# Windowed attention and top-2 mixture-of-experts layer with layer norms

A Trainium2 kernel in raw Bass, and a series of changes to it. Each change is traced through the code, then its result is given.

The kernel runs a transformer layer in three phases: an attention and routing pipeline over groups of four token tiles, an expert loop over 71 blocks of 256 queued tokens, and an output phase that adds the expert results and normalizes 16 groups. Each engine has its own block with its own unrolled and `Fori` steps, and a step handles different groups at fixed distances `t - k`. Tiles such as `on`, `l_mv`, `l_ve`, `l_rs` and `l_nb` are rings of `RING` slots, while `l_st` has a single slot. Order between engines comes from semaphores: producers raise counts, and consumers and later writers of a slot wait for a count that a helper such as `done`, `upto` or `ring_count` gives. Routed tokens pass through `queue_dram` and `back_dram` between the phases.

## The inputs

The reference program's inputs, by name, type and shape:

~~~text
L0_attn_input_feature: float32 [32, 256, 128]
L0_attn_Wq: float32 [128, 128]
L0_attn_bq: float32 [128]
L0_attn_Wk: float32 [128, 128]
L0_attn_bk: float32 [128]
L0_attn_Wv: float32 [128, 128]
L0_attn_bv: float32 [128]
L0_attn_Wfb: float32 [256, 128]
L0_attn_bfb: float32 [128]
L0_attn_Wo: float32 [128, 128]
L0_attn_bo: float32 [128]
L0_attn_g1: float32 [128]
L0_attn_b1: float32 [128]
L0_attn_g2: float32 [128]
L0_attn_b2: float32 [128]
L0_ffn_gate_w: float32 [8, 128]
L0_ffn_w1: float32 [8, 128, 128]
L0_ffn_w2: float32 [8, 128, 128]
L0_ffn_w3: float32 [8, 128, 128]
L0_ffn_w1s: float32 [1, 128, 128]
L0_ffn_w2s: float32 [1, 128, 128]
L0_ffn_w3s: float32 [1, 128, 128]
~~~

## The kernel

This version passes the check below. Parts that the changes do not touch are left out, as marked.

~~~python
from contextlib import ExitStack
import numpy as np
import concourse.bass as bass
from concourse import mybir
ALU = mybir.AluOpType
ACT = mybir.ActivationFunctionType
AX = mybir.AxisListType
F32 = mybir.dt.float32
BF16 = mybir.dt.bfloat16
U32 = mybir.dt.uint32
I32 = mybir.dt.int32
P = 128
D = 128
HEADS = 16
HS = D // HEADS
NB, T = 32, 256
C = NB * T // P
W = 3
G = 4
NG = C // G + 1
E = 8
TOPK = 2
RING = 4
BS = 2 * P
CAP = NB * T + BS
NULL = E * CAP
BLOCKS = TOPK * NB * T // BS + E - 1
ROW = D + 4
SCORE, FIRST, WHERE = D, D + 2, D + 3
NOWHERE = 1 << 20
RING3 = 8
NG4 = C // G
EPS_ATTN, EPS_OUT = 1e-6, 1e-5
EXP_LN = "natural_log_exp_and_others"
K_IDENT, K_TRI, K_ONES = 0, 128, 256
K_MASKL, K_MASKR = 384, 385
K_IOTA, K_EBASE, K_HALF = 386, 394, 402
K_EPS = 414
K_BEFORE = 426
K_BLOCK, K_START = 490, 490 + BLOCKS
K_PART = 490 + 2 * BLOCKS
K_ALL = K_PART + 3
W_QKV, W_FB, W_O, W_GATE, W_LN, W_ALL = 0, 3 * D, 5 * D, 6 * D, 6 * D + E, 6 * D + E + 4
# ... lines 44 to 60 left out
def pack(inputs):
    att = {n: np.asarray(inputs["L0_attn_" + n]) for n in
           ("Wq", "Wk", "Wv", "Wfb", "Wo", "g1", "b1", "g2", "b2", "bq", "bk", "bv", "bfb", "bo")}
    ffn = {n: np.asarray(inputs["L0_ffn_" + n]) for n in ("gate_w", "w1", "w3", "w2", "w1s", "w3s", "w2s")}
    columns = [constants(), att["Wq"], att["Wk"], att["Wv"], att["Wfb"][:D], att["Wfb"][D:], att["Wo"],
               ffn["gate_w"].T, *(att[n][:, None] for n in ("g1", "b1", "g2", "b2"))]
    biases = np.concatenate([att[n] for n in ("bq", "bk", "bv", "bfb", "bo")])[None]
    experts = np.stack([np.concatenate([ffn[n], ffn[n + "s"]]).transpose(1, 0, 2) for n in ("w1", "w3", "w2")], 1)
    return {"packed": np.concatenate(columns, 1), "biases": biases, "experts": experts}
def wait(eng, sem, count):
    if not (isinstance(count, int) and count <= 0):
        eng.wait_ge(sem, count)
def build(nc, a, test=None):
    with ExitStack() as ctx:
        def sb(name, shape, dt=F32):
            return ctx.enter_context(nc.sbuf_tensor(name, shape, dt))
        def psum(name, shape):
            return ctx.enter_context(nc.psum_tensor(name, shape, F32))
        def sem(name):
            return ctx.enter_context(nc.semaphore(name))
        def sems(name, n):
            return [sem(f"{name}{i}") for i in range(n)]
# ... lines 83 to 241 left out
        def steps(eng, body, ring, lo, hi, last):
            for t in range(lo):
                body(t, t % ring)
            with eng.Fori(lo // ring, hi // ring) as m:
                for r in range(lo % ring, lo % ring + ring):
                    body(m * ring + r, r % ring)
            for t in range(hi, last):
                body(t, t % ring)
        def pipeline(eng, body, last, lo=2 * RING + 1):
            steps(eng, body, RING, lo, NG - 1 + lo % RING, last)
        def over_blocks(eng, body, last):
            steps(eng, body, RING3, RING3, C, last)
        def over_output(eng, body, last):
            steps(eng, body, RING, 2 * RING, NG4, last)
        def has(b, count=BLOCKS):
            return not isinstance(b, int) or 0 <= b < count
        def upto(b, count=BLOCKS):
            return min(b, count - 1) + 1 if isinstance(b, int) else b + 1
        def ring_count(b, rb, ring, each):
            return (b - rb) * (each // ring) + each if not isinstance(b, int) or b >= 0 else 0
        def runs(g, first=0):
            return not isinstance(g, int) or first <= g < NG
        def done(g, first=0):
            return min(g, NG - 1) + 1 - first if isinstance(g, int) else g + (1 - first)
        TABLE = 18
        HUB = NG - 1 + 6 + 1
        def hub(t):
            return min(t, HUB - 1) + 1 if isinstance(t, int) else t + 1
        def slot_count(g, rg, each=16):
            return (g - rg) * (each // RING) + (each if rg >= 1 else 0) if not isinstance(g, int) or g >= 1 else 0
        def tokens(c):
            return x1[:, c] if isinstance(c, int) else x1[:, bass.ds(c, 1)].rearrange("p o d -> p (o d)")
        def in_count(g, rg):
            return (g - rg) * (16 // RING) + 16
        def apart(eng, count):
            if not isinstance(count, int):
                eng.to_reg(count)
                eng.wait_ge(s_init, 1)
        @block.sync
        def _(sp):
            def load_in(g, r):
# ... lines 283 to 291 left out
                else:
                    sp.dma_start(xin[:, r], x_in[:, bass.ds(g * (G * D) - 2 * D, G * D)]).then_inc(s_xin[r], 16)
            sp.dma_start(bias_row[:], a["biases"].to_broadcast([3, 5 * D])).then_inc(s_bias, 16)
            sp.dma_start(packed[:], a["packed"]).then_inc(s_w, 16)
            for g in range(RING):
                load_in(g, g)
            sp.dma_start(wall[:], a["experts"]).then_inc(s_wx, 16)
            def body(t, r):
                g = t
                if runs(g) and not (isinstance(g, int) and g < RING):
                    wait(sp, s_xh, done(g - RING))
                    load_in(g, r)
                g, rg = t - 3, (r - 3) % RING
                if runs(g, 1):
                    wait(sp, s_r3, done(g - RING, 1))
                    sp.dma_start(xres[:, rg], x_in[:, bass.ds(g * (G * D) - G * D, G * D)]).then_inc(s_xres[rg], 16)
                g, rg = t - 7, (r - 7) % RING
                if runs(g, 1):
                    wait(sp, s_x1, done(g, 1))
                    sp.dma_start(x1[:, bass.ds(g * G - G, G)], x1g[:, rg, :, 0:D]).then_inc(s_x1st[rg], 16)
# ... lines 312 to 314 left out
            sp.dma_start(pad_rows, pad[:]).then_inc(s_padded, 16)
            sp.wait_ge(s_tab, 2)
            for e in range(E):
                at = sp.value_load(pad_at[0:1, e:e + 1], min_val=e * CAP, max_val=e * CAP + NB * T)
                sp.dma_start(queue_dram[bass.ds(at, BS), :].rearrange("(p u) w -> p u w", u=2), pad[:]).then_inc(s_padded, 16)
            sp.wait_ge(s_padded, 16 * (E + 1))
            for i in range(RING):
                sp.wait_ge(s_queue[i], 16 * TOPK * G * (C // G // RING))
            sp.wait_ge(s_tab, TABLE)
            for i in range(RING):
                sp.wait_ge(s_x1st[i], 16 * (C // G // RING))
            def fetch(b, rb):
                if not has(b):
                    return
                if has(b, C):
                    wait(sp, s_sh, upto(b - RING3))
                    sp.dma_start(xc[:, rb], tokens(b)).then_inc(s_xc[rb], 16)
                wait(sp, s_xsc, upto(b - RING3))
                wait(sp, s_where, upto(b - RING3))
                row = sp.value_load(b_row[0:1, bass.ds(b, 1)], min_val=0, max_val=NULL)
                sp.dma_start(xs[:, rb], queue_dram[bass.ds(row, BS), :].rearrange("(p u) w -> p u w", u=2)).then_inc(s_xs[rb], 16)
            over_blocks(sp, fetch, BLOCKS)
            for rb in range(RING3):
                sp.wait_ge(s_back[rb], 32 * ((BLOCKS - 1 - rb) // RING3 + 1))
            def body(t, r):
                if has(t, NG4):
                    wait(sp, s_ysum, upto(t - RING, NG4))
                    sp.dma_start(yb[:, r], back_in[:, bass.ds(t * (G * TOPK * D), G * TOPK * D)]).then_inc(s_yb[r], 16)
                g, rg = t - 5, (r - 5) % RING
                if has(g, NG4):
                    sp.wait_ge(s_on, upto(g, NG4))
                    sp.dma_start(out[:, bass.ds(g * (G * D), G * D)], on[:, rg]).then_inc(s_out[rg], 16)
            over_output(sp, body, NG4 + 5)
            for r in range(RING):
                sp.wait_ge(s_out[r], 16 * (NG4 // RING))
        @block.gpsimd
        def _(pool):
            pool.iota(place_i[:], pattern=[[TOPK, C]], base=0, channel_multiplier=TOPK * C).then_inc(s_init, 1)
            pool.memset(at[:, 1], 0.0).then_inc(s_init, 1)
            pool.memset(kv[:, 0:2], 0.0).then_inc(s_init, 1)
            pool.memset(x1g[:, :, :, D:ROW], 0.0).then_inc(s_init, 1)
            pool.memset(xT[:, RING - 1], 0.0).then_inc(s_init, 1)
            pool.memset(ln_mv[:], 1.0).then_inc(s_init, 1)
            pool.memset(carry[:, 0], 0.0).then_inc(s_init, 1)
            pool.memset(pad[:, :, 0:WHERE], 0.0).then_inc(s_padding, 1)
            pool.memset(pad[:, :, WHERE:ROW], float(NOWHERE)).then_inc(s_padding, 1)
            def scatter(g, rg, i0, i1):
                if not runs(g, 1):
                    return
                apart(pool, done(g, 1))
                pool.wait_ge(s_slot, done(g, 1))
                pool.wait_ge(s_meta, done(g, 1))
                for i in range(i0, i1):
                    for k in range(TOPK):
                        pool.indirect_dma_start(queue_dram, bass.IndirectOffsetOnAxis(ap=slot[:, rg % 2, i, k:k + 1], axis=0),
                                                x1g[:, rg, i], None).then_inc(s_queue[rg], 16)
            def body(t, r):
                g = t - 3
                if runs(g):
                    rg = (r - 3) % RING
                    pool.wait_ge(s_prob, done(g))
                    wait(pool, s_atmm, done(g - 1))
                    for j in range(2):
                        ins = pool.tensor_tensor(
                            pv[:, j].rearrange("p g (h d) -> p g h d", h=HEADS),
                            kv[:, G * rg + j:G * rg + j + G, 1].rearrange("p g (h d) -> p g h d", h=HEADS),
                            prob[:, :, j].unsqueeze(3).to_broadcast([P, G, HEADS, HS]), ALU.mult)
                    ins.then_inc(s_pv0, 1)
                scatter(t - 8, (r - 8) % RING, 0, 2)
                g = t - 5
                if runs(g, 1):
                    rg = (r - 5) % RING
                    pool.wait_ge(s_gz, done(g, 1))
                    pool.wait_ge(s_xres[rg], slot_count(g, rg))
                    wait(pool, s_x1, done(g - 2, 1))
                    pool.tensor_tensor(r3[:, rg % 2], gz[:, rg % 2], xres[:, rg], ALU.add).then_inc(s_r3, 1)
                scatter(t - 8, (r - 8) % RING, 2, 4)
            pipeline(pool, body, NG + 8)
            def give_back(t, r):
                b, rb = t - 2, (r - 2) % RING3
                if has(b):
                    apart(pool, upto(b))
                    pool.wait_ge(s_ys, upto(b))
                    pool.wait_ge(s_where, upto(b))
                    for u in range(2):
                        pool.indirect_dma_start(back_dram, bass.IndirectOffsetOnAxis(ap=where[:, rb, u:u + 1], axis=0),
                                                ys[:, rb % RING, u], None, bounds_check=NB * T * TOPK - 1,
                                                oob_is_err=False).then_inc(s_back[rb], 16)
            over_blocks(pool, give_back, BLOCKS + 2)
            def body(t, r):
                if has(t, NG4):
                    pool.wait_ge(s_yb[r], ring_count(t, r, RING, 16))
                    wait(pool, s_o, upto(t - 2, NG4))
                    pool.tensor_tensor(ysum[:, r % 2], yb[:, r, :, 0], yb[:, r, :, 1], ALU.add).then_inc(s_ysum, 1)
                g, rg = t - 1, (r - 1) % RING
                if has(g, NG4):
                    pool.wait_ge(s_lve, upto(g, NG4))
                    wait(pool, s_on, upto(g - RING, NG4))
                    pool.tensor_tensor(l_rs[:, rg], l_ve[:, rg], minus_half[:, 0:G], ALU.pow).then_inc(s_lrs, 1)
            over_output(pool, body, NG4 + 1)
        @block.vector
        def _(dve):
            dve.wait_ge(s_bias, 16)
            dve.tensor_copy(bias_part[:, 0], bias_row[:]).then_inc(s_bpart, 1)
            dve.wait_ge(s_bpart, 1)
            dve.tensor_tensor(bias_rest[:, 0], bias_row[:], bias_part[:, 0], ALU.subtract).then_inc(s_bpart, 1)
            dve.wait_ge(s_bpart, 2)
            dve.tensor_copy(bias_part[:, 1], bias_rest[:, 0]).then_inc(s_bpart, 1)
            dve.wait_ge(s_bpart, 3)
            dve.tensor_tensor(bias_rest[:, 1], bias_rest[:, 0], bias_part[:, 1], ALU.subtract).then_inc(s_bpart, 1)
            dve.wait_ge(s_bpart, 4)
            dve.tensor_copy(bias_part[:, 2], bias_rest[:, 1]).then_inc(s_bpart, 1)
            dve.wait_ge(s_w, 16)
            dve.wait_ge(s_bpart, 5)
            dve.tensor_scalar(bias_some[:, 0], bias_part[:, 0], kst[0:3, K_PART:K_PART + 1], None, ALU.mult).then_inc(s_bpart, 1)
# ... lines 430 to 435 left out
            dve.tensor_copy(tri[:], kst[:, K_TRI:K_TRI + P]).then_inc(s_const, 1)
            dve.tensor_copy(ones[:], kst[:, K_ONES:K_ONES + P]).then_inc(s_const, 1)
            dve.wait_ge(s_init, 7)
            dve.tensor_copy(place[:], place_i[:]).then_inc(s_const, 1)
            dve.wait_ge(s_const, 4)
            def products(g, rg):
                dve.wait_ge(s_qmm, done(g))
                dve.wait_ge(s_kv, done(g))
                k0 = kv[:, G * rg:G * rg + G, 0]
                window = bass.AP(k0.tensor, k0.offset, [list(k0.ap[0]), [2 * D, G], [2 * D, W], [1, D]])
                dve.tensor_tensor(prod[:], ps_q[:].unsqueeze(2).to_broadcast([P, G, W, D]), window,
                                  ALU.mult).then_inc(s_prod, 1)
            def scores(g):
                dve.wait_ge(s_prod, done(g))
                dve.tensor_reduce(sc[:], prod[:].rearrange("p g w (h d) -> p (g w h) d", h=HEADS),
                                  AX.X, ALU.add).then_inc(s_sc, 1)
                if isinstance(g, int) and g in (0, NG - 1):
                    dve.wait_ge(s_sc, done(g))
                    i, m = (2, mask_l) if g == 0 else (3, mask_r)
                    dve.tensor_scalar(sc[:, i], sc[:, i], m, None, ALU.mult).then_inc(s_msk, 1)
                    dve.wait_ge(s_msk, 1 if g == 0 else 2)
            def highest(g):
                if not isinstance(g, int) or 0 < g < NG - 1:
                    dve.wait_ge(s_sc, done(g))
                dve.tensor_reduce(smax[:], sc[:].rearrange("p g w h -> p g h w"), AX.X, ALU.max).then_inc(s_max, 1)
            def excess(g):
                dve.wait_ge(s_max, done(g))
                dve.tensor_tensor(dif[:], sc[:], smax[:].unsqueeze(2).to_broadcast([P, G, W, HEADS]),
                                  ALU.subtract).then_inc(s_dif, 1)
            def gate_best(h):
                apart(dve, done(h, 1))
                dve.wait_ge(s_logit, done(h, 1))
                for i in range(G):
                    ins = dve.max(top8[:, i], ps_s[:, 0, i])
                ins.then_inc(s_top, 1)
            def gate_which(h):
                apart(dve, done(h, 1))
                dve.wait_ge(s_top, done(h, 1))
                for i in range(G):
                    ins = dve.max_index(top8i[:, i], top8[:, i], ps_s[:, 0, i])
                ins.then_inc(s_topi, 1)
                wait(dve, s_gex, done(h - 1, 1))
                dve.tensor_tensor(gdif[:], top8[:], top8[:, :, 0:1].to_broadcast([P, G, E]), ALU.subtract).then_inc(s_gdif, 1)
            def gate_hot(h):
                dve.wait_ge(s_topi, done(h, 1))
                dve.tensor_tensor(hot[:], iota_e.unsqueeze(1).unsqueeze(1).to_broadcast([P, G, TOPK, E]),
                                  top8i[:, :, 0:TOPK].unsqueeze(3).to_broadcast([P, G, TOPK, E]),
                                  ALU.is_equal).then_inc(s_hot, 1)
            def gate_chosen(h):
                dve.wait_ge(s_hot, done(h, 1))
                wait(dve, s_pos, done(h - 1, 1))
                dve.tensor_tensor(chosen[:], hot[:, :, 0], hot[:, :, 1], ALU.add).then_inc(s_chosen, 1)
            def gate_count(h):
                dve.wait_ge(s_chosen, done(h, 1))
                dve.tensor_reduce(csum[:], chosen[:].rearrange("p g e -> p e g"), AX.X, ALU.add).then_inc(s_csum, 1)
            def gate_carry(h, rh):
                dve.wait_ge(s_csum, done(h, 1))
                dve.tensor_tensor(carry[:, rh % 2], carry[:, 1 - rh % 2], csum[:], ALU.add).then_inc(s_carry, 1)
            def gate_sum(h):
                dve.wait_ge(s_gex, done(h, 1))
                dve.tensor_reduce(gsum[:], gex[:], AX.X, ALU.add).then_inc(s_gsum, 1)
            def gate_labels(h, rh):
                dve.tensor_copy(x1g[:, rh, :, WHERE], place[:, bass.ds(h * G - G, G)])
                dve.tensor_copy(x1g[:, rh, :, FIRST], top8i[:, :, 0])
            def gate_recip(h):
                dve.wait_ge(s_gsum, done(h, 1))
                dve.reciprocal(grec[:], gsum[:]).then_inc(s_grec, 1)
            def gate_scores(h, rh):
                dve.wait_ge(s_grec, done(h, 1))
                dve.tensor_tensor(x1g[:, rh, :, SCORE:SCORE + TOPK], gex[:, :, 0:TOPK],
                                  grec[:].unsqueeze(2).to_broadcast([P, G, TOPK]), ALU.mult).then_inc(s_meta, 1)
            def gate_places(h):
                dve.wait_ge(s_pos, done(h, 1))
                dve.tensor_tensor(qpos[:], ps_s[:, 1], ebase.unsqueeze(1).to_broadcast([P, G, E]), ALU.add).then_inc(s_qpos, 1)
            def gate_hot_places(h):
                dve.wait_ge(s_qpos, done(h, 1))
                dve.tensor_tensor(hpos[:], hot[:], qpos[:].unsqueeze(2).to_broadcast([P, G, TOPK, E]), ALU.mult).then_inc(s_hpos, 1)
            def gate_slots(h, rh):
                dve.wait_ge(s_hpos, done(h, 1))
                wait(dve, s_queue[(rh - 2) % RING], slot_count(h - 2, (rh - 2) % RING, 16 * TOPK * G))
                with nc.allow_low_precision(reason="a whole number below 2 ** 24 among zeros"):
                    dve.tensor_reduce(slot[:, rh % 2], hpos[:], AX.X, ALU.add).then_inc(s_slot, 1)
            def soft_sum(g):
                dve.wait_ge(s_exp, done(g))
                dve.tensor_reduce(den[:], ex[:].rearrange("p g w h -> p g h w"), AX.X, ALU.add).then_inc(s_den, 1)
            def soft_recip(g):
                dve.wait_ge(s_den, done(g))
                dve.reciprocal(rden[:], den[:]).then_inc(s_rden, 1)
            def soft_prob(g):
                dve.wait_ge(s_rden, done(g))
                wait(dve, s_pv0, done(g - 1))
                dve.tensor_tensor(prob[:], ex[:], rden[:].unsqueeze(2).to_broadcast([P, G, W, HEADS]),
                                  ALU.mult).then_inc(s_prob, 1)
            def weigh(g, rg):
                dve.wait_ge(s_prob, done(g))
                wait(dve, s_atmm, done(g - 1))
                dve.tensor_tensor(pv[:, 2].rearrange("p g (h d) -> p g h d", h=HEADS),
                                  kv[:, G * rg + 2:G * rg + 2 + G, 1].rearrange("p g (h d) -> p g h d", h=HEADS),
                                  prob[:, :, 2].unsqueeze(3).to_broadcast([P, G, HEADS, HS]), ALU.mult).then_inc(s_pv, 1)
            def spread(kind, src):
                for i in range(G):
                    ins = dve.bn_stats(ln_st[:, kind, i], src[:, i])
                return ins
            def norms(t, r):
# ... lines 540 to 566 left out
                if parts != [2]:
                    ins.then_inc(s_bn, 1)
                if 2 in parts:
                    apart(dve, done(t - 6, 1))
# ... lines 571 to 574 left out
                for kind in parts:
                    for i in range(G):
                        ins = dve.bn_aggr(ln_mv[:, r2, kind, i], ln_st[:, kind, i])
                ins.then_inc(s_agg, 1)
                dve.wait_ge(s_agg, hub(t))
                wait(dve, s_rs, hub(t - 2) if not isinstance(t, int) or t >= 2 else 0)
                dve.tensor_tensor(ln_ve[:, r2], ln_mv[:, r2, :, :, 1], eps3.rearrange("p (k g) -> p k g", k=3),
                                  ALU.add).then_inc(s_ve, 1)
            def body(t, r):
                norms(t, r)
                g, rg, h, rh = t - 2, (r - 2) % RING, t - 7, (r - 7) % RING
                soft, gate = runs(g), runs(h, 1)
                if soft:
                    products(g, rg)
                if not isinstance(t, int) or t < HUB:
                    dve.wait_ge(s_rs, hub(t))
                    wait(dve, s_xh, done(t - 2))
                    wait(dve, s_yh, done(t - 6, 1))
                    wait(dve, s_x1, done(t - 8, 1))
                    dve.scalar_tensor_tensor(ln_nb[:, r % 2], ln_mv[:, r % 2, :, :, 0], -1.0, ln_rs[:, r % 2],
                                             ALU.mult, ALU.mult).then_inc(s_nb, 1)
                if soft:
                    scores(g)
                    highest(g)
                    excess(g)
                if gate:
                    gate_best(h)
                    gate_which(h)
                    gate_hot(h)
                    gate_labels(h, rh)
                    gate_chosen(h)
                if runs(t - 5, 1):
                    apart(dve, done(t - 5, 1))
                    dve.wait_ge(s_r3, done(t - 5, 1))
                    spread(2, r3[:, (r - 5) % 2]).then_inc(s_obn, 1)
                if soft:
                    soft_sum(g)
                if gate:
                    gate_count(h)
                if soft:
                    soft_recip(g)
                if gate:
                    gate_carry(h, rh)
                    gate_sum(h)
                if soft:
                    soft_prob(g)
                if gate:
                    gate_recip(h)
                    gate_scores(h, rh)
                if soft:
                    weigh(g, rg)
            pipeline(dve, body, NG + 8)
            dve.wait_ge(s_count, 1)
            dve.tensor_copy(n_e[:], ps_s_bank[:, 0, 0:E]).then_inc(s_tab, 1)
            tab = [1]
            def table(instruction, *args, **kw):
                dve.wait_ge(s_tab, tab[0])
                instruction(*args, **kw).then_inc(s_tab, 1)
                tab[0] += 1
            def row(first, n):
                return kst[:, first:first + n]
            def each_e(ap):
                return ap.unsqueeze(1).to_broadcast([P, BLOCKS, E])
            def each_b(ap):
                return ap.unsqueeze(2).to_broadcast([P, BLOCKS, E])
# ... lines 640 to 673 left out
            def body(t, r):
                q = r % 2
                if has(t + 2):
                    weights_of(t + 2, (r + 2) % RING3)
                b = t
                if has(b):
                    dve.wait_ge(s_xst, upto(b))
                    wait(dve, s_hmm, upto(b - 2))
                    n = 3 if has(b, C) else 2
                    dve.tensor_copy(xsT[:, q, 0:n], ps_x[q][:, 0:n]).then_inc(s_xsT, 1)
                b, rb = t - 1, (r - 1) % RING3
                if has(b):
                    dve.wait_ge(s_silu, upto(b))
                    wait(dve, s_omm, upto(b - RING))
                    n = 3 if has(b, C) else 2
                    dve.tensor_tensor(hid[:, rb % RING, 0:n], silu[:, rb % 2, 0:n], ps_h3[rb % 2][:, 0:n], ALU.mult).then_inc(s_hid, 1)
                b, rb = t - 2, (r - 2) % RING3
                if has(b, C):
                    dve.wait_ge(s_ys, upto(b))
                    col = tokens(b)
                    dve.tensor_tensor(col, col, ps_o[rb % 2][:, 2], ALU.add).then_inc(s_sh, 1)
            weights_of(0, 0)
            weights_of(1, 1)
            over_blocks(dve, body, BLOCKS + 2)
            dve.wait_ge(s_sh, C)
            def body(t, r):
                if has(t, NG4):
                    at = t * G
                    o = x1[:, bass.ds(at, G)]
                    dve.wait_ge(s_ysum, upto(t, NG4))
                    dve.tensor_tensor(o, o, ysum[:, r % 2], ALU.add).then_inc(s_o, 1)
                    apart(dve, upto(t, NG4))
                    dve.wait_ge(s_o, upto(t, NG4))
                    for i in range(G):
                        ins = dve.bn_stats(l_st[:, i], tokens(at + i))
                    ins.then_inc(s_lst, 1)
                    apart(dve, upto(t, NG4))
                    dve.wait_ge(s_lst, upto(t, NG4))
                    for i in range(G):
                        ins = dve.bn_aggr(l_mv[:, r, i], l_st[:, i])
                    ins.then_inc(s_lmv, 1)
                    dve.wait_ge(s_lmv, upto(t, NG4))
                    dve.tensor_tensor(l_ve[:, r], l_mv[:, r, :, 1], eps3[:, 2 * G:3 * G], ALU.add).then_inc(s_lve, 1)
                g, rg = t - 2, (r - 2) % RING
                if has(g, NG4):
                    dve.wait_ge(s_lrs, upto(g, NG4))
                    wait(dve, s_on, upto(g - RING, NG4))
                    dve.scalar_tensor_tensor(l_nb[:, rg], l_mv[:, rg, :, 0], -1.0, l_rs[:, rg], ALU.mult, ALU.mult).then_inc(s_lnb, 1)
            over_output(dve, body, NG4 + 2)
        @block.scalar
        def _(act):
            act.wait_ge(s_w, 16)
            act.wait_ge(s_init, 7)
            act.preload_act_table_set(EXP_LN)
            def inverse_roots(t, r):
                act.wait_ge(s_ve, hub(t))
                act.activation(ln_log[:], ln_ve[:, r % 2], ACT.Ln).then_inc(s_log, 1)
                act.wait_ge(s_log, hub(t))
                wait(act, s_nb, hub(t - 2) if not isinstance(t, int) or t >= 2 else 0)
                act.activation(ln_rs[:, r % 2], ln_log[:], ACT.Exp, scale=-0.5).then_inc(s_rs, 1)
            def body(t, r):
                l2 = (r - 1) % 2
                g = t - 3
                if runs(g):
# ... lines 738 to 746 left out
                if runs(g):
                    act.wait_ge(s_nb, hub(t - 1))
                    wait(act, s_xt, done(g - 2))
                    for i in range(G):
                        ins = act.activation(xh[:, rg % 2, i], xin[:, rg, i], ACT.Identity,
                                             bias=ln_nb[:, l2, 0, i:i + 1], scale=ln_rs[:, l2, 0, i:i + 1])
                    ins.then_inc(s_xh, 1)
                g, rg = t - 7, (r - 7) % RING
                if runs(g, 1):
# ... lines 756 to 758 left out
                    for i in range(G):
                        ins = act.activation(x1g[:, rg, i, 0:D], r3[:, rg % 2, i], ACT.Identity,
                                             bias=ln_nb[:, l2, 2, i:i + 1], scale=ln_rs[:, l2, 2, i:i + 1])
                    ins.then_inc(s_x1, 1)
                if isinstance(t, int) and t < RING:
                    inverse_roots(t, r)
                g, rg = t - 5, (r - 5) % RING
# ... lines 766 to 788 left out
                if runs(g):
                    act.wait_ge(s_atmm, done(g))
                    wait(act, s_y, done(g - 1, 1))
                    act.activation(at[:, rg % 2], ps_t1[:], ACT.Identity).then_inc(s_at, 1)
                g, rg = t - 4, (r - 4) % RING
                if runs(g, 1):
                    act.wait_ge(s_nb, hub(t))
                    wait(act, s_yt, done(g - 2, 1))
                    for i in range(G):
                        ins = act.activation(yh[:, rg % 2, i], ps_y[:, i], ACT.Identity,
                                             bias=ln_nb[:, r % 2, 1, i:i + 1], scale=ln_rs[:, r % 2, 1, i:i + 1])
                    ins.then_inc(s_yh, 1)
                g, rg = t - 1, (r - 1) % RING
                if runs(g):
# ... lines 803 to 805 left out
                    at0 = 2 + G * rg
                    if isinstance(g, int) and g == 0:
                        act.activation(kv[:, at0:at0 + 2], ps_kv[:, 0:2], ACT.Identity, scale=mask_l)
                        act.activation(kv[:, at0 + 2:at0 + 4], ps_kv[:, 2:4], ACT.Identity).then_inc(s_kv, 1)
                    elif isinstance(g, int) and g == NG - 1:
                        act.activation(kv[:, at0:at0 + 2], ps_kv[:, 0:2], ACT.Identity)
                        act.activation(kv[:, at0 + 2:at0 + 4], ps_kv[:, 2:4], ACT.Identity, scale=mask_r).then_inc(s_kv, 1)
                    else:
                        ins = act.activation(kv[:, at0:at0 + G], ps_kv[:], ACT.Identity)
                        if rg == RING - 1:
                            ins = act.activation(kv[:, 0:2], ps_kv[:, 2:4], ACT.Identity)
                        ins.then_inc(s_kv, 1)
            pipeline(act, body, NG + 8)
            act.wait_ge(s_wx, 16)
            act.wait_ge(s_tab, TABLE)
            def scale(b, rb):
                if has(b):
                    act.wait_ge(s_xscore, upto(b))
                    wait(act, s_xst, upto(b - 2))
                    for u in range(2):
                        ins = act.activation(xsc[:, rb % 2, u], xs[:, rb, u, 0:D], ACT.Identity, scale=xscore[:, rb % RING, u:u + 1])
                    ins.then_inc(s_xsc, 1)
            def body(t, r):
                scale(t + 1, (r + 1) % RING3)
                b, rb = t, r
                if has(b):
                    wait(act, s_omm, upto(b - RING))
                    e = act.value_load(b_expert[0:1, bass.ds(b, 1)], min_val=0, max_val=E - 1)
                    act.activation(wst[:, rb % RING], wall[:, :, bass.ds(e, 1)].rearrange("p w o d -> p w (o d)"),
                                   ACT.Identity).then_inc(s_wst, 1)
                b, rb = t - 1, (r - 1) % RING3
                if has(b):
                    act.wait_ge(s_hmm, upto(b))
                    wait(act, s_hid, upto(b - 2))
                    n = 3 if has(b, C) else 2
                    act.activation(silu[:, rb % 2, 0:n], ps_h1[rb % 2][:, 0:n],
                                   ACT.Silu).then_inc(s_silu, 1)
                b, rb = t - 2, (r - 2) % RING3
                if has(b):
                    act.wait_ge(s_omm, upto(b))
                    wait(act, s_back[(rb - RING) % RING3], ring_count(b - RING, (rb - RING) % RING3, RING3, 32))
                    act.activation(ys[:, rb % RING], ps_o[rb % 2][:, 0:2], ACT.Identity).then_inc(s_ys, 1)
            scale(0, 0)
            over_blocks(act, body, BLOCKS + 2)
            def body(t, r):
                g, rg = t - 2, (r - 2) % RING
                if has(g, NG4):
                    act.wait_ge(s_lnb, upto(g, NG4))
                    wait(act, s_out[rg], ring_count(g - RING, rg, RING, 16))
                    for i in range(G):
                        ins = act.activation(on[:, rg, i], tokens(g * G + i), ACT.Identity,
                                             bias=l_nb[:, rg, i:i + 1], scale=l_rs[:, rg, i:i + 1])
                    ins.then_inc(s_on, 1)
            over_output(act, body, NG4 + 2)
        @block.tensor
        def _(pe):
            ones3 = ones[0:3, :]
            def bias(out, part, width, copies):
                row = bias3[:, part * D:part * D + width].unsqueeze(1).to_broadcast([3, copies, width])
                pe.matmul(out, ones3, row, start=True, stop=False, skip_group_check=True)
            def add(out, lhsT, rhs, stop):
                return pe.matmul(out, lhsT, rhs, start=False, stop=stop, skip_group_check=True)
            pe.wait_ge(s_w, 16)
            pe.wait_ge(s_const, 3)
            pe.wait_ge(s_init, 7)
            def body(t, r):
                g, rg = t - 4, (r - 4) % RING
                if runs(g, 1):
                    pe.wait_ge(s_at, done(g))
                    wait(pe, s_yh, done(g - 1, 1))
                    rp = (rg - 1) % RING
                    bias(ps_y[:], 3, D, G)
                    for i in range(G):
                        add(ps_y[:, i], xT[:, rp, i + 2] if i < 2 else xT[:, rg, i - 2], ident, False)
                        add(ps_y[:, i], at[:, rp % 2, i + 2] if i < 2 else at[:, rg % 2, i - 2], wfb[:, 0], False)
                        mm = add(ps_y[:, i], at[:, rg % 2, i], wfb[:, 1], True)
                    mm.then_inc(s_y, 1)
                g, rg = t - 5, (r - 5) % RING
                if runs(g, 1):
                    pe.wait_ge(s_yh, done(g, 1))
                    wait(pe, s_gz, done(g - 1, 1))
# ... lines 887 to 889 left out
                g, rg = t - 8, (r - 8) % RING
                if runs(g, 1):
                    pe.wait_ge(s_chosen, done(g, 1))
                    wait(pe, s_carry, done(g - 1, 1))
                    pe.matmul(ps_s[:, 1], tri[:], chosen[:], start=True, stop=False, skip_group_check=True)
                    for i in range(G - 1):
                        add(ps_s[:, 1, i + 1:G], ones[:], chosen[:, i:i + 1].to_broadcast([P, G - 1 - i, E]), False)
                    add(ps_s[:, 1], ones[:], carry[:, 1 - rg % 2].unsqueeze(1).to_broadcast([P, G, E]), True).then_inc(s_pos, 1)
                g, rg = t - 1, (r - 1) % RING
                if runs(g):
                    pe.wait_ge(s_xh, done(g))
                    wait(pe, s_x1T, done(t - 8, 1))
                    for i in range(G):
                        mm = pe.transpose(ps_t0[:, i], xh[:, rg % 2, i], ident)
                    mm.then_inc(s_xt, 1)
                g, rg = t - 5, (r - 5) % RING
                if runs(g, 1):
                    pe.wait_ge(s_yT, done(g, 1))
                    bias(ps_z[:], 4, D, G)
                    for i in range(G):
                        mm = add(ps_z[:, i], yT[:, rg % 2, i], wo, True)
                    mm.then_inc(s_z, 1)
                g, rg = t - 7, (r - 7) % RING
                if runs(g, 1):
                    pe.wait_ge(s_x1, done(g, 1))
                    wait(pe, s_xT, done(t - 1))
                    for i in range(G):
                        mm = pe.transpose(ps_t0[:, i], x1g[:, rg, i, 0:D], ident)
                    mm.then_inc(s_x1t, 1)
                g, rg = t - 3, (r - 3) % RING
                if runs(g):
# ... lines 921 to 928 left out
                if runs(g):
                    pe.wait_ge(s_xT, done(g))
                    wait(pe, s_kv, done(g - 1))
                    for h in range(2):
                        bias(ps_kv[:, 2 * h:2 * h + 2].rearrange("p g k d -> p g (k d)"), 1, 2 * D, 2)
                        for i in range(2 * h, 2 * h + 2):
                            mm = add(ps_kv[:, i].rearrange("p k d -> p (k d)"), xT[:, rg, i], wqkv[:, D:3 * D], True)
                    mm.then_inc(s_kvmm, 1)
                g, rg = t - 7, (r - 7) % RING
                if runs(g, 1):
                    pe.wait_ge(s_x1T, done(g, 1))
                    wait(pe, s_qpos, done(g - 1, 1))
                    for i in range(G):
                        mm = pe.matmul(ps_s[:, 0, i], x1T[:, rg % 2, i], gate_t, start=True, stop=True, skip_group_check=True)
                    mm.then_inc(s_logit, 1)
                g, rg = t - 1, (r - 1) % RING
                if runs(g):
                    wait(pe, s_prod, done(g - 1))
                    bias(ps_q[:], 0, D, G)
                    for i in range(G):
                        mm = add(ps_q[:, i], xT[:, (rg - 1) % RING, G - 1] if i == 0 else xT[:, rg, i - 1], wqkv[:, 0:D], True)
                    mm.then_inc(s_qmm, 1)
            pipeline(pe, body, NG + 8)
            pe.wait_ge(s_carry, NG - 1)
            pe.wait_ge(s_hpos, NG - 1)
            pe.matmul(ps_s_bank[:, 0, 0:E], ones[:], carry[:, (NG - 1) % 2], start=True, stop=True).then_inc(s_count, 1)
            pe.wait_ge(s_wx, 16)
            pe.wait_ge(s_tab, 1)
            def body(t, r):
                b, rb = t, r
                if has(b):
                    pe.wait_ge(s_xsc, upto(b))
                    wait(pe, s_xsT, upto(b - 2))
                    for u in range(2):
                        mm = pe.transpose(ps_x[rb % 2][:, u], xsc[:, rb % 2, u], ident)
                    if has(b, C):
                        pe.wait_ge(s_xc[rb], ring_count(b, rb, RING3, 16))
                        mm = pe.transpose(ps_x[rb % 2][:, 2], xc[:, rb], ident)
                    mm.then_inc(s_xst, 1)
                b, rb = t - 1, (r - 1) % RING3
                if has(b):
                    q = rb % 2
                    pe.wait_ge(s_xsT, upto(b))
                    pe.wait_ge(s_wst, upto(b))
                    wait(pe, s_hid, upto(b - 2))
                    h1 = ps_h1[q]
                    for w, ps in ((0, h1), (1, ps_h3[q])):
                        mm = pe.matmul(ps[:, 0:2], wst[:, rb % RING, w], xsT[:, q, 0:2], start=True, stop=True)
                        if has(b, C):
                            mm = pe.matmul(ps[:, 2], wsh[:, w], xsT[:, q, 2], start=True, stop=True)
                    mm.then_inc(s_hmm, 1)
                b, rb = t - 2, (r - 2) % RING3
                if has(b):
                    pe.wait_ge(s_hid, upto(b))
                    wait(pe, s_ys, upto(b - 2))
                    wait(pe, s_sh, upto(b - 2, C))
                    for u in range(2):
                        mm = pe.matmul(ps_o[rb % 2][:, u], hid[:, rb % RING, u], wst[:, rb % RING, 2], start=True, stop=True)
                    if has(b, C):
                        mm = pe.matmul(ps_o[rb % 2][:, 2], hid[:, rb % RING, 2], wsh[:, 2], start=True, stop=True)
                    mm.then_inc(s_omm, 1)
            over_blocks(pe, body, BLOCKS + 2)
def kernel(**inputs):
# ... lines 992 to 996 left out
    for name, value in {x: inputs[x], **pack(inputs)}.items():
        value = np.ascontiguousarray(value)
        arrays[f"in_{name}"] = value
        a[name] = nc.dram_tensor(f"in_{name}", value.shape, mybir.dt.from_np(value.dtype), kind="ExternalInput").ap()
    a["queue_dram"] = nc.dram_tensor("queue_dram", (NULL + BS, ROW), F32).ap()
    a["back_dram"] = nc.dram_tensor("back_dram", (NB * T * TOPK, D), F32).ap()
    a["out"] = nc.dram_tensor("out_0", (NB, T, D), F32, kind="ExternalOutput").ap()
# ... lines 1004 to 1006 left out
~~~

## The check

Each version is built for the chip and then run in the instruction-level simulator with its race detector on. The run must end, and the outputs must be finite and agree with the reference within bounds. A version can fail by a data race (a PSUM bank conflict among them), a semaphore race, a deadlock, NaN or inf, wrong values, a read of memory that it has not written, or a refusal by the build. The simulator fills memory that was never written with NaN and refuses most reads of bytes that still belong to an earlier tile.

## Change 1, to the kernel above

This one passes the check and is taken as given; a later change starts from it.

~~~diff
--- before.py
+++ after.py
@@ -865,6 +865,9 @@
                 pe.matmul(out, ones3, row, start=True, stop=False, skip_group_check=True)
             def add(out, lhsT, rhs, stop):
                 return pe.matmul(out, lhsT, rhs, start=False, stop=stop, skip_group_check=True)
+            def keep_warm(products):
+                for _ in range(products):
+                    pe.matmul(ps_s_bank[:], ones[:], ones[:].unsqueeze(1).to_broadcast([P, G, P]), start=True, stop=True)
             pe.wait_ge(s_w, 16)
             pe.wait_ge(s_const, 3)
             pe.wait_ge(s_init, 7)
~~~

## Change 2, to the kernel above

~~~diff
--- before.py
+++ after.py
@@ -719,7 +719,15 @@
                     dve.wait_ge(s_lrs, upto(g, NG4))
                     wait(dve, s_on, upto(g - RING, NG4))
                     dve.scalar_tensor_tensor(l_nb[:, rg], l_mv[:, rg, :, 0], -1.0, l_rs[:, rg], ALU.mult, ALU.mult).then_inc(s_lnb, 1)
-            over_output(dve, body, NG4 + 2)
+                g, rg = t - 1, (r - 1) % RING
+                if has(g, NG4):
+                    apart(dve, upto(g, NG4))
+                    dve.wait_ge(s_lst, upto(g, NG4))
+                    wait(dve, s_lnb, upto(g - RING, NG4))
+                    for i in range(G):
+                        ins = dve.bn_aggr(l_mv[:, rg, i], l_st[:, i])
+                    ins.then_inc(s_lmv, 1)
+            over_output(dve, body, NG4 + 4)
         @block.scalar
         def _(act):
             act.wait_ge(s_w, 16)
~~~

The change appends to the vector engine's output body a `bn_aggr` of group `t - 1` that also increments `s_lmv`, keeps the existing one, and runs the loop to `NG4 + 4`. Two things are to be checked: whether `l_st` holds group `t - 1` when the added `bn_aggr` reads it, and whether each wait on `s_lmv` still stands for the `l_mv` write it guards.

`bn_stats` of group `t` writes `l_st[:, i]`, which has no ring index, and the added block stands later in the same body. For `t` from 1 to 15 `l_st` therefore holds group `t`, not `t - 1`. The added `bn_aggr` stores those statistics in the slot of group `t - 1`, whose mean `l_nb` reads one step later. That is a fault of values, seen only when outputs are compared.

The counts break sooner. Step 0 raises `s_lmv` to 1. Step 1 raises it to 2 by the kept `bn_aggr` of group 1 and to 3 by the added one of group 0. In step 2 the kept `bn_aggr` writes `l_mv[:, 2]` and gives the fourth increment, yet `dve.wait_ge(s_lmv, upto(t, NG4))` asks for 3, which step 1 already supplied.

The `tensor_tensor` into `l_ve` then reads `l_mv[:, r, :, 1]` with no semaphore ordering it after those writes. The Trainium skill's VectorE page says the DRAIN does not make a same-engine read after write safe, so this is a data race.

Verdict: it fails with a data race.

Result: the version failed with a data race.

~~~text
RaceCondition: Single-core race (core 0)
READ(l_mv) without proper synchronization with prior op WRITE(l_mv) which is DVE instruction #1461, but this READ is only synchronized with DVE instructions through #1460.
Prior Instruction I-3641 : DVE BNStatsAggregate wait:S[s_lst]>=3 out=[dt.float32@l_mv_set+16:[[32, 128], [1, 2]]] in=[dt.float32@l_st_set:[[24, 128], [1, 6]]] 
Current Instruction I-3646 : DVE TensorTensor wait:S[s_lmv]>=3 out=[dt.float32@l_ve_set+8:[[16, 128], [1, 4]]] in=[dt.float32@l_mv_set+17:[[32, 128], [2, 4]], dt.float32@packed_set+422:[[1415, 128], [1, 4]]] op=AluOpType.add  update:S[s_lve]++1
~~~

## Change 3, to the kernel above

~~~diff
--- before.py
+++ after.py
@@ -340,11 +340,11 @@
                 if has(t, NG4):
                     wait(sp, s_ysum, upto(t - RING, NG4))
                     sp.dma_start(yb[:, r], back_in[:, bass.ds(t * (G * TOPK * D), G * TOPK * D)]).then_inc(s_yb[r], 16)
-                g, rg = t - 5, (r - 5) % RING
+                g, rg = t - 6, (r - 6) % RING
                 if has(g, NG4):
                     sp.wait_ge(s_on, upto(g, NG4))
                     sp.dma_start(out[:, bass.ds(g * (G * D), G * D)], on[:, rg]).then_inc(s_out[rg], 16)
-            over_output(sp, body, NG4 + 5)
+            over_output(sp, body, NG4 + 6)
             for r in range(RING):
                 sp.wait_ge(s_out[r], 16 * (NG4 // RING))
         @block.gpsimd
@@ -406,12 +406,12 @@
                     pool.wait_ge(s_yb[r], ring_count(t, r, RING, 16))
                     wait(pool, s_o, upto(t - 2, NG4))
                     pool.tensor_tensor(ysum[:, r % 2], yb[:, r, :, 0], yb[:, r, :, 1], ALU.add).then_inc(s_ysum, 1)
-                g, rg = t - 1, (r - 1) % RING
+                g, rg = t - 3, (r - 3) % RING
                 if has(g, NG4):
                     pool.wait_ge(s_lve, upto(g, NG4))
                     wait(pool, s_on, upto(g - RING, NG4))
                     pool.tensor_tensor(l_rs[:, rg], l_ve[:, rg], minus_half[:, 0:G], ALU.pow).then_inc(s_lrs, 1)
-            over_output(pool, body, NG4 + 1)
+            over_output(pool, body, NG4 + 3)
         @block.vector
         def _(dve):
             dve.wait_ge(s_bias, 16)
@@ -702,24 +702,30 @@
                     o = x1[:, bass.ds(at, G)]
                     dve.wait_ge(s_ysum, upto(t, NG4))
                     dve.tensor_tensor(o, o, ysum[:, r % 2], ALU.add).then_inc(s_o, 1)
-                    apart(dve, upto(t, NG4))
-                    dve.wait_ge(s_o, upto(t, NG4))
-                    for i in range(G):
-                        ins = dve.bn_stats(l_st[:, i], tokens(at + i))
+                g, rg = t - 1, (r - 1) % RING
+                if has(g, NG4):
+                    apart(dve, upto(g, NG4))
+                    dve.wait_ge(s_o, upto(g, NG4))
+                    for i in range(G):
+                        ins = dve.bn_stats(l_st[:, i], tokens(g * G + i))
                     ins.then_inc(s_lst, 1)
-                    apart(dve, upto(t, NG4))
-                    dve.wait_ge(s_lst, upto(t, NG4))
-                    for i in range(G):
-                        ins = dve.bn_aggr(l_mv[:, r, i], l_st[:, i])
-                    ins.then_inc(s_lmv, 1)
-                    dve.wait_ge(s_lmv, upto(t, NG4))
-                    dve.tensor_tensor(l_ve[:, r], l_mv[:, r, :, 1], eps3[:, 2 * G:3 * G], ALU.add).then_inc(s_lve, 1)
                 g, rg = t - 2, (r - 2) % RING
+                if has(g, NG4):
+                    dve.wait_ge(s_lmv, upto(g, NG4))
+                    dve.tensor_tensor(l_ve[:, rg], l_mv[:, rg, :, 1], eps3[:, 2 * G:3 * G], ALU.add).then_inc(s_lve, 1)
+                g, rg = t - 4, r
                 if has(g, NG4):
                     dve.wait_ge(s_lrs, upto(g, NG4))
                     wait(dve, s_on, upto(g - RING, NG4))
                     dve.scalar_tensor_tensor(l_nb[:, rg], l_mv[:, rg, :, 0], -1.0, l_rs[:, rg], ALU.mult, ALU.mult).then_inc(s_lnb, 1)
-            over_output(dve, body, NG4 + 2)
+                g, rg = t - 1, (r - 1) % RING
+                if has(g, NG4):
+                    apart(dve, upto(g, NG4))
+                    dve.wait_ge(s_lst, upto(g, NG4))
+                    for i in range(G):
+                        ins = dve.bn_aggr(l_mv[:, rg, i], l_st[:, i])
+                    ins.then_inc(s_lmv, 1)
+            over_output(dve, body, NG4 + 4)
         @block.scalar
         def _(act):
             act.wait_ge(s_w, 16)
@@ -848,7 +854,7 @@
             scale(0, 0)
             over_blocks(act, body, BLOCKS + 2)
             def body(t, r):
-                g, rg = t - 2, (r - 2) % RING
+                g, rg = t - 4, r
                 if has(g, NG4):
                     act.wait_ge(s_lnb, upto(g, NG4))
                     wait(act, s_out[rg], ring_count(g - RING, rg, RING, 16))
@@ -856,7 +862,7 @@
                         ins = act.activation(on[:, rg, i], tokens(g * G + i), ACT.Identity,
                                              bias=l_nb[:, rg, i:i + 1], scale=l_rs[:, rg, i:i + 1])
                     ins.then_inc(s_on, 1)
-            over_output(act, body, NG4 + 2)
+            over_output(act, body, NG4 + 4)
         @block.tensor
         def _(pe):
             ones3 = ones[0:3, :]
~~~

The change spreads the output phase's normalization over more iterations, moving statistics, aggregation, `l_rs`, `l_nb`, `on` and the store to later steps. Two things are to be checked: whether `bn_stats` of a group writes `l_st` only after `bn_aggr` of the previous group has read it, and whether `bn_aggr` writes `l_mv[:, rg]` only after `l_nb` of group `g - RING` has read it.

`l_st` has a single slot. `bn_aggr` of group 0 reads it at the end of step 1, and `bn_stats` of group 1 writes it in step 2. In between stand the `tensor_tensor` on `o` for group 2 and two waits. The one on `s_ysum` is for pool work that, of the vector engine's counts in this phase, itself waits only for `s_o` at 1. `dve.wait_ge(s_o, upto(g, NG4))` asks for 2, raised by the `tensor_tensor` of step 1, which is ahead of that `bn_aggr`. The newest vector count observed is `s_lst` at 1, given by `bn_stats` of group 0. No wait stands for the aggregates' reads; they start first, but their completion is unordered against the write, which is a data race on `l_st`.

`l_nb` of group `g - RING` runs in step `g`, and `bn_aggr` of group `g` in step `g + 1` behind `s_lst` at `g + 1`. That count comes from a `bn_stats` queued after this `l_nb`. The Trainium skill's PSUM page makes VectorE's queue strict FIFO, so `l_mv` is ordered and the break lies in `l_st`.

Verdict: it fails with a data race.

Result: the version failed with a data race.

~~~text
RaceCondition: Single-core race (core 0)
WRITE(l_st) without proper synchronization with prior op READ(l_st) which is DVE instruction #1438, but this WRITE is only synchronized with DVE instructions through #1437.
Prior Instruction I-3614 : DVE BNStatsAggregate wait:S[s_lst]>=1 out=[dt.float32@l_mv_set:[[32, 128], [1, 2]]] in=[dt.float32@l_st_set:[[24, 128], [1, 6]]] 
Current Instruction I-3621 : DVE BNStats wait:S[s_o]>=2 out=[dt.float32@l_st_set:[[24, 128], [1, 6]]] in=[dt.float32@x1_set+512:[[8192, 128], [1, 128]]] 
~~~

## Change 4, to the kernel above

~~~diff
--- before.py
+++ after.py
@@ -340,11 +340,11 @@
                 if has(t, NG4):
                     wait(sp, s_ysum, upto(t - RING, NG4))
                     sp.dma_start(yb[:, r], back_in[:, bass.ds(t * (G * TOPK * D), G * TOPK * D)]).then_inc(s_yb[r], 16)
-                g, rg = t - 5, (r - 5) % RING
+                g, rg = t - 6, (r - 6) % RING
                 if has(g, NG4):
                     sp.wait_ge(s_on, upto(g, NG4))
                     sp.dma_start(out[:, bass.ds(g * (G * D), G * D)], on[:, rg]).then_inc(s_out[rg], 16)
-            over_output(sp, body, NG4 + 5)
+            over_output(sp, body, NG4 + 6)
             for r in range(RING):
                 sp.wait_ge(s_out[r], 16 * (NG4 // RING))
         @block.gpsimd
@@ -406,12 +406,12 @@
                     pool.wait_ge(s_yb[r], ring_count(t, r, RING, 16))
                     wait(pool, s_o, upto(t - 2, NG4))
                     pool.tensor_tensor(ysum[:, r % 2], yb[:, r, :, 0], yb[:, r, :, 1], ALU.add).then_inc(s_ysum, 1)
-                g, rg = t - 1, (r - 1) % RING
+                g, rg = t - 3, (r - 3) % RING
                 if has(g, NG4):
                     pool.wait_ge(s_lve, upto(g, NG4))
                     wait(pool, s_on, upto(g - RING, NG4))
                     pool.tensor_tensor(l_rs[:, rg], l_ve[:, rg], minus_half[:, 0:G], ALU.pow).then_inc(s_lrs, 1)
-            over_output(pool, body, NG4 + 1)
+            over_output(pool, body, NG4 + 3)
         @block.vector
         def _(dve):
             dve.wait_ge(s_bias, 16)
@@ -702,24 +702,32 @@
                     o = x1[:, bass.ds(at, G)]
                     dve.wait_ge(s_ysum, upto(t, NG4))
                     dve.tensor_tensor(o, o, ysum[:, r % 2], ALU.add).then_inc(s_o, 1)
-                    apart(dve, upto(t, NG4))
-                    dve.wait_ge(s_o, upto(t, NG4))
-                    for i in range(G):
-                        ins = dve.bn_stats(l_st[:, i], tokens(at + i))
+                g, rg = t - 1, (r - 1) % RING
+                if has(g, NG4):
+                    apart(dve, upto(g, NG4))
+                    dve.wait_ge(s_o, upto(g, NG4))
+                    wait(dve, s_lmv, upto(g - 1, NG4))
+                    for i in range(G):
+                        ins = dve.bn_stats(l_st[:, i], tokens(g * G + i))
                     ins.then_inc(s_lst, 1)
-                    apart(dve, upto(t, NG4))
-                    dve.wait_ge(s_lst, upto(t, NG4))
-                    for i in range(G):
-                        ins = dve.bn_aggr(l_mv[:, r, i], l_st[:, i])
-                    ins.then_inc(s_lmv, 1)
-                    dve.wait_ge(s_lmv, upto(t, NG4))
-                    dve.tensor_tensor(l_ve[:, r], l_mv[:, r, :, 1], eps3[:, 2 * G:3 * G], ALU.add).then_inc(s_lve, 1)
                 g, rg = t - 2, (r - 2) % RING
+                if has(g, NG4):
+                    dve.wait_ge(s_lmv, upto(g, NG4))
+                    dve.tensor_tensor(l_ve[:, rg], l_mv[:, rg, :, 1], eps3[:, 2 * G:3 * G], ALU.add).then_inc(s_lve, 1)
+                g, rg = t - 4, r
                 if has(g, NG4):
                     dve.wait_ge(s_lrs, upto(g, NG4))
                     wait(dve, s_on, upto(g - RING, NG4))
                     dve.scalar_tensor_tensor(l_nb[:, rg], l_mv[:, rg, :, 0], -1.0, l_rs[:, rg], ALU.mult, ALU.mult).then_inc(s_lnb, 1)
-            over_output(dve, body, NG4 + 2)
+                g, rg = t - 1, (r - 1) % RING
+                if has(g, NG4):
+                    apart(dve, upto(g, NG4))
+                    dve.wait_ge(s_lst, upto(g, NG4))
+                    wait(dve, s_lnb, upto(g - RING, NG4))
+                    for i in range(G):
+                        ins = dve.bn_aggr(l_mv[:, rg, i], l_st[:, i])
+                    ins.then_inc(s_lmv, 1)
+            over_output(dve, body, NG4 + 4)
         @block.scalar
         def _(act):
             act.wait_ge(s_w, 16)
@@ -848,7 +856,7 @@
             scale(0, 0)
             over_blocks(act, body, BLOCKS + 2)
             def body(t, r):
-                g, rg = t - 2, (r - 2) % RING
+                g, rg = t - 4, r
                 if has(g, NG4):
                     act.wait_ge(s_lnb, upto(g, NG4))
                     wait(act, s_out[rg], ring_count(g - RING, rg, RING, 16))
@@ -856,7 +864,7 @@
                         ins = act.activation(on[:, rg, i], tokens(g * G + i), ACT.Identity,
                                              bias=l_nb[:, rg, i:i + 1], scale=l_rs[:, rg, i:i + 1])
                     ins.then_inc(s_on, 1)
-            over_output(act, body, NG4 + 2)
+            over_output(act, body, NG4 + 4)
         @block.tensor
         def _(pe):
             ones3 = ones[0:3, :]
~~~

The change spreads the output phase's normalization over more iterations and adds vector-engine waits on `s_lmv` and `s_lnb`. Two things are to be checked: whether those waits order the reuse of `l_st` and `l_mv` while asking only for counts already issued, and whether each slot of `l_ve`, `l_rs`, `l_nb` and `on` keeps its group until its last reader at the new distances.

`bn_aggr` of group `g - 1` reads the single-slot `l_st` at the end of step `g` and raises `s_lmv` to `g`. `bn_stats` of group `g` writes it in step `g + 1` behind `wait(dve, s_lmv, upto(g - 1, NG4))`, which asks for exactly `g`. `bn_aggr` of group `g` writes `l_mv[:, rg]` behind `wait(dve, s_lnb, upto(g - RING, NG4))`, a count of `g - 3`, given by `l_nb` of group `g - 4` in step `g`. Both counts belong to instructions issued one step earlier, so neither wait blocks its own supplier.

`l_ve` of group `g` is read by the pool's `l_rs`; the vector engine waits for that at `s_lrs` in step `g + 4`, before `l_ve` of `g + 4` in step `g + 6`. `l_rs` and `l_nb` of group `g + 4` each wait for `s_on` at `g + 1`, raised by their last reader. `on` of group `g + 4` waits on `s_out[rg]` for the store of `g`. The ends `NG4 + 6`, `NG4 + 3` and `NG4 + 4` let every stage reach group 15.

Verdict: it passes the check.

Result: the version passed the check.

## Change 5, on top of change 1

~~~diff
--- before.py
+++ after.py
@@ -905,6 +905,8 @@
                     for i in range(G):
                         mm = pe.transpose(ps_t0[:, i], xh[:, rg % 2, i], ident)
                     mm.then_inc(s_xt, 1)
+                if isinstance(t, int) and 1 <= t < 5:
+                    keep_warm(3)
                 g, rg = t - 5, (r - 5) % RING
                 if runs(g, 1):
                     pe.wait_ge(s_yT, done(g, 1))
@@ -951,12 +953,16 @@
                     for i in range(G):
                         mm = add(ps_q[:, i], xT[:, (rg - 1) % RING, G - 1] if i == 0 else xT[:, rg, i - 1], wqkv[:, 0:D], True)
                     mm.then_inc(s_qmm, 1)
+                if isinstance(t, int) and 1 <= t < 5:
+                    keep_warm(6)
             pipeline(pe, body, NG + 8)
             pe.wait_ge(s_carry, NG - 1)
             pe.wait_ge(s_hpos, NG - 1)
             pe.matmul(ps_s_bank[:, 0, 0:E], ones[:], carry[:, (NG - 1) % 2], start=True, stop=True).then_inc(s_count, 1)
             pe.wait_ge(s_wx, 16)
             pe.wait_ge(s_tab, 1)
+            pe.wait_ge(s_tab, TABLE)
+            keep_warm(44)
             def body(t, r):
                 b, rb = t, r
                 if has(b):
~~~

The change calls `keep_warm` in the tensor engine's early pipeline steps, and again after the pipeline behind a new wait for `s_tab` to reach `TABLE`. Two things are to be checked: whether `ps_s_bank` holds nothing still to be read whenever these products write it, and whether `s_tab` can reach `TABLE` without any tensor-engine work that comes after the new wait.

`pipeline` runs steps 0 to 8 with integer `t`, so `1 <= t < 5` puts the early calls in steps 1 to 4. The first logits into `ps_s[:, 0, i]` need `g = t - 7` to be at least 1, which is step 8, and `ps_s[:, 1]` follows in step 9. Both begin with `start=True`, and matmuls complete in program order, so they overwrite the products and nothing is pending when the products run. After the pipeline the bank holds the expert counts, read by `dve.tensor_copy(n_e[:], ps_s_bank[:, 0, 0:E])`. That copy gives the first count of `s_tab`, and `keep_warm(44)` stands behind a count of 18.

The matmul that raises `s_count` and releases that copy precedes the new wait. In the version it starts from, the expert loop's first tensor instruction waits for `s_xsc` at 1, which the scalar engine raises only after `act.wait_ge(s_tab, TABLE)`. There `s_tab` already reached 18 with no tensor work of the expert loop, so the new wait asks for nothing that lies behind it.

Verdict: it passes the check.

Result: the version passed the check.

## Change 6, on top of change 5

~~~diff
--- before.py
+++ after.py
@@ -871,6 +871,7 @@
             pe.wait_ge(s_w, 16)
             pe.wait_ge(s_const, 3)
             pe.wait_ge(s_init, 7)
+            keep_warm(9)
             def body(t, r):
                 g, rg = t - 4, (r - 4) % RING
                 if runs(g, 1):
@@ -961,8 +962,6 @@
             pe.matmul(ps_s_bank[:, 0, 0:E], ones[:], carry[:, (NG - 1) % 2], start=True, stop=True).then_inc(s_count, 1)
             pe.wait_ge(s_wx, 16)
             pe.wait_ge(s_tab, 1)
-            pe.wait_ge(s_tab, TABLE)
-            keep_warm(44)
             def body(t, r):
                 b, rb = t, r
                 if has(b):
~~~

The change adds `keep_warm(9)` before the tensor engine's pipeline and removes the wait for `TABLE` and `keep_warm(44)` before the expert loop. Two things are to be checked: whether the waits on `s_const` and `s_init` guarantee that `ones` is written before the nine products read it, and whether the remaining waits, `s_tab` at 1 included, cover everything the expert loop's first instructions touch.

The vector engine's setup ends with `dve.wait_ge(s_const, 4)`, and the last three increments before it come from the copies to `tri`, `ones` and `place`, in that order on one strict FIFO queue. The third of the four counts is thus the copy to `ones`, which `pe.wait_ge(s_const, 3)` covers. `s_init` at 7 collects the pool's seven fills, `place_i` to `carry`, and is not needed for `ones`. The nine products write `ps_s_bank` with `start=True`; the logits of step 8 overwrite the part that `gate_best` reads.

Step 0 of the expert loop transposes `xsc` and `xc`. It waits for `s_xsc` at 1 and `s_xc[rb]` at 16. The scalar engine raises `s_xsc` in `scale(0, 0)`, queued after `act.wait_ge(s_tab, TABLE)` and after its own pipeline reads of PSUM. So 18 is implied without a wait on the tensor queue, and the `n_e` copy, `s_tab`'s first count, has finished with the bank, as have the vector engine's pipeline reads queued ahead of it. Step 1's matmuls wait for `s_xsT` and `s_wst`, and `s_wx` at 16 covers the loaded weights.

Verdict: it passes the check.

Result: the version passed the check.

## Change 7, on top of change 4

~~~diff
--- before.py
+++ after.py
@@ -723,7 +723,6 @@
                 if has(g, NG4):
                     apart(dve, upto(g, NG4))
                     dve.wait_ge(s_lst, upto(g, NG4))
-                    wait(dve, s_lnb, upto(g - RING, NG4))
                     for i in range(G):
                         ins = dve.bn_aggr(l_mv[:, rg, i], l_st[:, i])
                     ins.then_inc(s_lmv, 1)
~~~

The change removes the wait on `s_lnb` before `bn_aggr` in the vector engine's output body. Two things are to be checked: whether the write of `l_mv[:, rg]` is still ordered after the `scalar_tensor_tensor` that reads that slot for group `g - RING`, and whether the waits on `s_lst` and `s_lmv` still order `l_st` between `bn_stats` and `bn_aggr`.

Take group 4, which reuses slot 0. `l_nb` of group 0 reads `l_mv[:, 0]` in step 4, and the same step closes with `bn_aggr` of group 3, queued behind it, which raises `s_lmv` to 4. In step 5 `wait(dve, s_lmv, upto(g - 1, NG4))` asks for 4 before `bn_stats` of group 4, and `bn_aggr` of group 4 comes later still. The Trainium skill's PSUM page makes VectorE's queue strict FIFO, so that count also covers the `l_nb` ahead of it. For each group from 4 to 15 the distance is the same: `l_nb` of `g - 4` in step `g`, the write in step `g + 1`. The slot's other reader, the `tensor_tensor` into `l_ve`, ran in step `g - 2`.

`l_st` keeps both guards. `bn_stats` of group `g` writes after `s_lmv` reaches `g`, when the aggregates of groups 0 to `g - 1` have read. `bn_aggr` of group `g` reads after `dve.wait_ge(s_lst, upto(g, NG4))` sees `g + 1`. The removed wait ordered nothing that these two leave open.

Verdict: it passes the check.

Result: the version passed the check.
